# A change to a kernel

A Trainium2 kernel in raw Bass. Each change is traced through the code before it is run; then its result is given, and at the end why.

## The inputs

From the reference program:

~~~python
kernel_name = 'mk_vit_tower_d1_tok_img1024_r4_e47d9e'
~~~

The reference program's inputs, by name, type and shape:

~~~text
x: float32 [64, 3, 96, 96]
L0_tok_cls_token: float32 [1, 1, 256]
L0_tok_cls_pos_embedding: float32 [1, 1, 256]
L0_tok_ln1_g: float32 [768]
L0_tok_ln1_b: float32 [768]
L0_tok_W: float32 [768, 256]
L0_tok_bias: float32 [256]
L0_tok_ln2_g: float32 [256]
L0_tok_ln2_b: float32 [256]
L0_attn_Wqkv: float32 [256, 768]
L0_attn_bqkv: float32 [768]
L0_attn_Wout: float32 [256, 256]
L0_attn_bout: float32 [256]
L0_ffn_W1: float32 [1024, 256]
L0_ffn_b1: float32 [1024]
L0_ffn_W2: float32 [256, 1024]
L0_ffn_b2: float32 [256]
~~~

## The kernel

This version passes the check below. Parts that the changes do not touch are left out, as marked.

~~~python
from contextlib import ExitStack
import numpy as np
import concourse.bass as bass
from concourse import mybir
ALU = mybir.AluOpType
ACT = mybir.ActivationFunctionType
AX = mybir.AxisListType
F32 = mybir.dt.float32
BF16 = mybir.dt.bfloat16
B, CH, IMG, PS = 64, 3, 96, 16
HP = IMG // PS
TOK = HP * HP + 1
D = 256
NH, HD = 16, 16
F = 1024
PD = CH * PS * PS
KP = PD // 128
NT = B * TOK // 128
RL = B * TOK - 128 * NT
COLS = B * TOK
NG = (B + 2) // 3
K3 = 3 * TOK
PW = K3
HC = NH // 2
VROW = 2 * D
LAG = 9
HB = LAG - 3
EPS = 1e-5
MAGIC = 12582912.0
QB = 127.0
NW = F * D
CANVAS = 6 * COLS + (NT + 1) * PD
def shape_constants():
# ... lines 34 to 53 left out
    turn[64:K3] = np.roll(turn[64:K3], TOK, 0)
    return np.concatenate([np.eye(128), vmask, pmask, taken, patch, ~patch, hot, by_tile, pe, cos, sin, turn], 1).astype(np.float32)
FTAB = 128 + NH + 4 + 2 + 2 + TOK + NT + 1 + D
TURN = TOK + 255
NTAB = FTAB + 2 * TURN + 128
def live(t, n):
    return not isinstance(t, int) or 0 <= t < n
def steps(eng, body, first, last, end, begin=0):
    for s in range(begin, first):
        body(s, s % 2)
    with eng.Fori(first, last - 1, 2) as s:
        body(s, 0)
        body(s + 1, 1)
    for s in range(last, end):
        body(s, s % 2)
def vit_block(nc, a, out):
    with ExitStack() as ctx:
        def sb(name, shape, dt=F32):
            return ctx.enter_context(nc.sbuf_tensor(name, shape, dt))
        def sem(name):
            return ctx.enter_context(nc.semaphore(name))
# ... lines 75 to 94 left out
        PE_ROWS, QK_ROWS, O_ROWS = (0, D), (D, 3 * D), (3 * D, 4 * D)
# ... lines 96 to 114 left out
        vsc = nc.dram_tensor("vsc", (COLS + 16, VROW), F32, kind="Internal").ap()
        def carve(region, layout):
# ... lines 117 to 128 left out
            assert at <= region.shape[1], (at, region.shape)
            return made
        early = big[:, 0:6 * COLS]
        w_raw, offs, brow, bhi, bres, bmid = carve(early, [
# ... lines 133 to 136 left out
        GPX = 6 * PD
# ... lines 138 to 140 left out
        ps = ctx.enter_context(nc.psum_tensor("ps", [128, 8, 512], F32))
        names = (
# ... lines 143 to 147 left out
            "orow v_ready v_evac v_blank v_stored0 v_stored1 v_zero p_zero vb0 vb1 "
            "s_ready s_max s_sub s_exp s_tot s_rec s_norm p_turned4 p_turned5 p_evac4 p_evac5 "
            "o_ready o_canvas "
            "m_set z_ready r_sum r_stat r_aggr r_var r_rstd r_nmr r_norm r_amax r_rnd r_bias n_turned "
# ... lines 152 to 154 left out
        S = {n: sem(n) for n in names}
        ld_x = [sem(f"ld_x{t}") for t in range(NT + 1)]
        def cols(canvas, t, n):
            return canvas[:, :, bass.ds(128 * t, n)]
        def spread_row(v, n, parts=128):
            return bass.AP(v.tensor, v.offset, [[0, parts], [1, n]])
        def two(name, shape, dt=F32):
            return [sb(f"{name}{u}", shape, dt) for u in range(2)]
        xT = [front[:, KP * (D + 128 * u):KP * (D + 128 * (u + 1))].rearrange("p (k c) -> p k c", c=128) for u in range(2)]
        st = two("st", [128, 4, 6])
        mv = two("mv", [128, 4, 2])
        rs = two("rs", [128, 4])
        nmr = two("nmr", [128, 2])
        ymid = [back[:, D * (1 + u):D * (2 + u)] for u in range(2)]
        turned = sb("turned", [128, 2 * 128 * HB])
        hnT = turned[:, :].rearrange("p (k c) -> p k c", k=2)
        vt = two("vt", [128, 2, HC, 2, HD])
        hn = two("hn", [128, D])
        spun = sb("spun", [128, 4 * 512])
        qa, qb = ([spun[:, 512 * (v + u):512 * (v + u + 1)].rearrange("p (m c) -> p m c", m=2) for u in range(2)]
                  for v in (0, 2))
        qs = sb("qs", [128, 2, 256])
        pr = carve(front[:, :], 3 * [([NH, 64], F32)]) + [pr3]
        vb = [sb("vb0", [128, 3, D]), back[:, :].rearrange("p (i d) -> p i d", i=3)]
        mx, tot, rec = (two(name, [128, NH]) for name in ("mx", "tot", "rec"))
        pT0, = carve(turned[:, :], [([HC, PW], F32)])
        pT1, nT0, nT1, ob0, ob1 = carve(spun[:, :], [([HC, PW], F32)] + 2 * [([2, 128], BF16)] + 2 * [([D], F32)])
        pT, nT, ob = (pT0, pT1), (nT0, nT1), (ob0, ob1)
        def rows(t):
            return RL if isinstance(t, int) and t == NT else 128
        def war(eng, s, t, behind=2):
            if not isinstance(t, int) or t >= behind:
                eng.wait_ge(S[s], t - behind + 1)
        def apart(eng, s, n):
            eng.wait_ge(s, n)
            eng.sem_inc(S["apart"], 1)
        ps_xT = bass.AP(ps, 0, [[4096, 128], [128, KP], [1, 128]])
        ps_mean = ps[:, 6, 0:D]
        ps_off = ps[:, 7, 0:D]
        def ps_y(u):
            return ps[:, 2 + u, 0:D]
        ps_pos = ps[:, 4, 0:D]
        ps_hT = ps[:, 5, 0:D].rearrange("p (k c) -> p k c", k=2)
        ps_v = ps[:, 5, D:2 * D]
        def ps_qk(u):
            return ps[:, 6 + u % 2, :].rearrange("p (m c) -> p m c", m=2)
        def pair_cols(u):
            return min(256, COLS - 256 * (u // 2))
        def hn_canvas(t, n):
            return hnT[:, :, 128 * (t % HB):128 * (t % HB) + n]
        def images(p):
            return min(3, B - 3 * p)
        def score_rows(p):
            return 128 if images(p) == 3 else TOK
        def ps_s(p):
            return bass.AP(ps, 0, [[4096, score_rows(p)], [512, 4], [TOK, 4], [1, TOK]])
        ps_w = ps[:, 4, D:D + 2]
        def ps_pT(p, b):
            return bass.AP(ps, 512 * b, [[4096, 128], [128, 4], [1, TOK * images(p)]])
        def ps_out(u):
            return ps[:, 6 + u, 0:2 * PW].rearrange("p (m c) -> p m c", m=2)
        def token_pairs(p):
            return (PW * p + TOK * images(p) - 1) // 256 + 1
        ps_z = ps[:, 0, 0:D]
        ps_nT = ps[:, 1, 0:D].rearrange("p (k c) -> p k c", k=2)
        ps_f = bass.AP(ps, 1024, [[4096, 128], [1, F]])
        ps_n2T = bass.AP(ps, 2048, [[4096, 128], [128, 8], [1, 128]])
        def ps_e(u):
            return ps[:, 6 + u, 0:D]
        block = ctx.enter_context(nc.Block())
        @block.sync
        def _(sp):
            def load_x(t):
                n = rows(t)
                sp.dma_start(ximg[0:n, t, :], a["x"][128 * t:128 * t + n, :]).then_inc(ld_x[t], 16)
            w_rows = a["W"].rearrange("(k p) n -> p k n", p=128)
            sp.dma_start(w_raw[:, 0:3, :], w_rows[:, 0:3, :]).then_inc(S["ld_w0"], 16)
            sp.dma_start(w_raw[:, 3:6, :], w_rows[:, 3:6, :]).then_inc(S["ld_w1"], 16)
            sp.wait_ge(S["ld_w0"], 16)
            load_x(0)
            load_x(1)
            sp.wait_ge(S["ld_offs"], 16)
            load_x(2)
            load_x(3)
            sp.dma_start(w_o[:], a["Wo"].rearrange("(k p) n -> p k n", p=128)).then_inc(S["ld_o"], 16)
            sp.dma_start(offs[0:112, 4 * D:7 * D], spread_row(a["offsets"][4 * D:7 * D], 3 * D, 112)).then_inc(S["ld_rows"], 16)
            load_x(4)
            load_x(5)
            sp.dma_start(w_qk[:], a["Wqk"].rearrange("(k p) n -> p k n", p=128)).then_inc(S["ld_qk"], 16)
            load_x(6)
            sp.dma_start(w_v[:], a["Wv"].rearrange("(k p) n -> p k n", p=128)).then_inc(S["ld_v"], 16)
            load_x(7)
            sp.dma_start(tab[:, FTAB:NTAB], a["table"][:, FTAB:NTAB]).then_inc(S["ld_rot"], 16)
            load_x(8)
            sp.dma_start(wide[:, D:2 * D + F], spread_row(a["rows"][D:2 * D + F], D + F)).then_inc(S["ld_wide"], 16)
            for t in range(9, NT + 1):
                load_x(t)
            def store_values(t):
                n = 128 if t < NT else RL + 16
                sp.wait_ge(S["v_evac"], t + 1)
                sp.dma_start(vsc[128 * t:128 * t + n, :], vt[t % 2][0:n, :, :, :, :].rearrange("p e g a c -> p (e g a c)")
                             ).then_inc(S[f"v_stored{t % 2}"], 16)
            def load_values(p):
                if p < 2:
                    sp.wait_ge(S["v_zero"], p + 1)
                else:
                    sp.wait_ge(S["o_ready"], p - 1)
                k = images(p)
                for e in range(2):
                    src = bass.AP(vsc.tensor, PW * p * VROW + e * D, [[VROW, 48], [TOK * VROW, k], [1, D]])
                    sp.dma_start(vb[p % 2][64 * e:64 * e + 48, 0:k, :], src).then_inc(S[f"vb{p % 2}"], 16)
            for t in range(NT):
# ... lines 267 to 276 left out
            sp.wait_ge(S["v_stored0"], 16 * (NT // 2 + 1))
            for p in range(2, NG):
                load_values(p)
            flat_out = out.rearrange("b t d -> (b t) d")
# ... lines 281 to 287 left out
        def _(pe):
            def weight_means():
                pe.wait_ge(S["g1_done"], 1)
                for k in range(KP):
                    if k % 3 == 0:
                        pe.wait_ge(S[f"ld_w{k // 3}"], 16)
                    mm = pe.matmul(ps_mean, bass.AP(g1s, k, [[KP, 128], [0, 128]]), w_raw[:, k, :],
                                   start=(k == 0), stop=(k == KP - 1))
                mm.then_inc(S["mrow"], 1)
            def patch_offset():
                for k in range(KP):
                    mm = pe.matmul(ps_off, bass.AP(byp, k, [[2 * KP + 2, 128], [0, 128]]), w_raw[:, k, :],
                                   start=(k == 0), stop=(k == KP - 1))
                mm.then_inc(S["crow"], 1)
            def out_offset():
                pe.wait_ge(S["ld_o"], 16)
                for k in range(2):
                    mm = pe.matmul(ps[0:K3, 7, 0:D], bass.AP(byp, 2 * KP + k, [[2 * KP + 2, 128], [0, K3]]),
                                   w_o[:, k, :], start=(k == 0), stop=(k == 1))
                mm.then_inc(S["orow"], 1)
            def add_rows(dst, t, which, only=False):
                a0, a1 = which
                return pe.matmul(dst, hot[:, bass.ds(128 * t, rows(t))], pos_rows[:, a0:a1], start=only, stop=True)
            def turn_pixels(t):
                pe.wait_ge(ld_x[t], 16)
                if t == 0:
                    pe.wait_ge(S["ld_tab"], 16)
                war(pe, "x_evac", t, 1)
                n = rows(t)
                for k in range(KP):
                    mm = pe.transpose(ps_xT[:, k, 0:n], ximg[0:n, t, 128 * k:128 * k + 128], ident[0:n, 0:n])
                mm.then_inc(S["x_turned"], 1)
            def patch_product(t):
                pe.wait_ge(S["x_evac"], t + 1)
                war(pe, "y_scaled", t)
                n, dst = rows(t), ps_y(t % 2)
                for k in range(KP):
                    if t == 0:
                        pe.wait_ge(S["wg_done"], k + 1)
                    mm = pe.matmul(dst[0:n, :], xT[t % 2][:, k, 0:n], w_in[:, k, :], start=(k == 0),
                                   stop=(k == KP - 1))
                mm.then_inc(S["y_ready"], 1)
            def position_rows(t):
                if t == 0:
                    pe.wait_ge(S["b_done"], 1)
                pe.wait_ge(S["hot_done"], max(1, min(t, 16)))
                war(pe, "h_ready", t, 1)
                add_rows(ps_pos[0:rows(t), :], t, PE_ROWS, only=True).then_inc(S["pos_ready"], 1)
            def value_product(t):
                pe.wait_ge(S["h_canvas"], min(t + HB - 1, NT + 1))
                war(pe, "v_evac", t, 1)
                if t == 0:
                    pe.wait_ge(S["ld_v"], 16)
                n = rows(t)
                for k in range(2):
                    mm = pe.matmul(ps_v[0:n, :], hn_canvas(t, n)[:, k, :], w_v[:, k, :], start=(k == 0), stop=(k == 1))
                mm.then_inc(S["v_ready"], 1)
            def turn_h(t):
                pe.wait_ge(S["h_norm"], t + 1)
                war(pe, "h_canvas", t, 1)
                war(pe, "v_evac", t, HB)
                n = rows(t)
                for k in range(2):
                    mm = pe.transpose(ps_hT[:, k, 0:n], hn[t % 2][0:n, 128 * k:128 * k + 128], ident[0:n, 0:n])
                mm.then_inc(S["h_turned"], 1)
            def qk_product(u):
                j, half = u // 2, u % 2
                pe.wait_ge(S["h_canvas"], min(2 * j + 2, NT + 1))
                war(pe, "qk_rot", u)
                if u == 0:
                    pe.wait_ge(S["ld_qk"], 16)
# ... lines 359 to 364 left out
                                  start=(k == 0), stop=False)
                    c0 += QK_ROWS[0]
                    mm = pe.matmul(dst[:, m, 0:n], pos_rows[:, c0:c0 + 128], hot[:, 256 * j:256 * j + n],
                                   start=False, stop=True)
                mm.then_inc(S["qk_ready"], 1)
            def weight_total():
                pe.wait_ge(S["w_abs"], 2)
                pe.wait_ge(S["h_ready"], NT + 1)
                pe.matmul(ps_w, onesf[:, :], wabs[:, :], start=True, stop=True).then_inc(S["w_tot"], 1)
            def early_step(s):
                turn_pixels(s)
                patch_product(s - 1)
                if s == 5:
                    out_offset()
                if live(s - 4, NT + 1):
                    turn_h(s - 4)
                if live(s - 2, NT + 1):
                    position_rows(s - 2)
            def patch_step(s):
                if live(s - 1, NT + 1):
                    patch_product(s - 1)
                if live(s, NT + 1):
                    turn_pixels(s)
                if live(s - LAG, NT + 2):
                    qk_product(s - LAG)
                if live(s - LAG, NT + 1):
                    value_product(s - LAG)
                if live(s - 4, NT + 1):
                    turn_h(s - 4)
                if live(s - 2, NT + 1):
                    position_rows(s - 2)
                if s == NT + LAG:
                    weight_total()
            pe.wait_ge(S["cset"], 1)
            for i in range(9):
                pe.matmul(ps[:, 7, 0:128], onesf[:, :], onesf[:, :], start=True, stop=True)
            weight_means()
            turn_pixels(0)
            patch_offset()
            for s in range(1, LAG):
                early_step(s)
            for s in range(LAG, NT + LAG - 1):
                patch_step(s)
            def scores(p):
                pe.wait_ge(S["q_canvas"], token_pairs(p))
                pe.wait_ge(S["qk_canvas"], token_pairs(p))
                war(pe, "s_sub", p, 1)
                def product(q, i, row0, token0, n):
                    a, c, r0 = PW * p, q // 2, q % 2 * 64
                    rhs = bass.AP(big, qkT[r0:r0 + 64, 2 + c, a + TOK * i:a + TOK * i + TOK].offset,
                                  [[CANVAS, 64], [2 * COLS, 4], [1, TOK]])
                    dst = ps[row0:row0 + n, q, 0:4 * TOK]
                    return pe.matmul(dst.rearrange("p (j t) -> p j t", j=4),
                                     qkT[r0:r0 + 64, c, a + token0:a + token0 + n], rhs, start=True, stop=True)
                for c in range(2):
                    both = (2 * c, 2 * c + 1)
                    if images(p) == 3:
                        for q in both:
                            product(q, 1, 0, 0, 64)
                            product(q, 1, 64, TOK - 10, 64)
                        for q in both:
                            product(q, 2, 64, 2 * TOK, TOK)
                            mm = product(q, 0, 0, 0, TOK)
                    else:
                        for q in both:
                            mm = product(q, 0, 0, 0, TOK)
                mm.then_inc(S["s_ready"], 1)
            def turn_probs(p):
                if p == 0:
                    pe.wait_ge(S["ld_rot"], 16)
                    pe.wait_ge(S["w_rc"], 1)
                pe.wait_ge(S["s_norm"], p + 1)
                n = score_rows(p)
                flat = pr[p % 4][:, :, :].rearrange("p h t -> p (h t)")
                for b in (4, 5):
                    war(pe, f"p_evac{b}", p, 1)
                    for g in range(4):
                        at0 = 2 * 64 * (4 * (b - 4) + g)
                        mm = pe.transpose(ps[:, b, 128 * g:128 * g + n], flat[0:n, at0:at0 + 128],
                                          (in_order if n == 128 else ident)[0:n, 0:n])
                    mm.then_inc(S[f"p_turned{b}"], 1)
            def attend(p):
                war(pe, "o_canvas", p)
                if p < 2:
                    pe.wait_ge(S["qk_rot"], NT + 1 + p)
                pe.wait_ge(S["p_evac4"], p + 1)
                pe.wait_ge(S["p_evac5"], p + 1)
                pe.wait_ge(S[f"vb{p % 2}"], 32 * (p // 2 + 1))
                for m in range(2):
                    for i in range(images(p)):
                        for c in range(4):
                            g = 4 * m + c
                            mm = pe.matmul(ps_out(p % 2)[32 * c:32 * c + 32, m, TOK * i:TOK * i + TOK],
                                           vb[p % 2][:, i, 2 * HD * g:2 * HD * g + 2 * HD],
                                           pT[p % 2][:, g, TOK * i:TOK * i + TOK], start=True, stop=True)
                mm.then_inc(S["o_ready"], 1)
            def attention_step(s):
                scores(s)
                attend(s - 4)
                turn_probs(s - 3)
            pe.wait_ge(S["y_scaled"], NT + 1)
            scores(0)
            patch_step(NT + LAG - 1)
            scores(1)
            patch_step(NT + LAG)
            scores(2)
            patch_step(NT + LAG + 1)
            scores(3)
            pe.wait_ge(S["h_ready"], NT + 1)
            pe.wait_ge(S["v_evac"], NT + 1)
            turn_probs(0)
            for s in range(4, NG):
                attention_step(s)
            pe.wait_ge(S["ld_o"], 16)
            def out_product(t):
                pe.wait_ge(S["o_canvas"], min(NG, (128 * t + 127) // PW + 1))
                war(pe, "r_sum", t, 1)
                n = rows(t)
                for k in range(2):
                    pe.matmul(ps_z[0:n, :], qkT[:, k, 128 * t:128 * t + n], w_o[:, k, :], start=(k == 0), stop=False)
                add_rows(ps_z[0:n, :], t, O_ROWS).then_inc(S["z_ready"], 1)
            def turn_n(t):
                pe.wait_ge(S["r_rnd"], t + 1)
                war(pe, "n_evac", t, 1)
                n = rows(t)
                for k in range(2):
                    mm = pe.transpose(ps_nT[:, k, 0:n], hn[t % 2][0:n, 128 * k:128 * k + 128], ident[0:n, 0:n])
                mm.then_inc(S["n_turned"], 1)
            def up(t):
                pe.wait_ge(S["n_evac"], t + 1)
                war(pe, "f_sum", t, 1)
                n = rows(t)
                for j in range(2):
                    for k in range(2):
                        mm = pe.matmul(ps_f[0:n, 512 * j:512 * j + 512], nT[t % 2][:, k, 0:n],
                                       w1t[:, k, 512 * j:512 * j + 512], start=(k == 0), stop=(k == 1))
                mm.then_inc(S["f_ready"], 1)
            def turn_hidden(t):
                pe.wait_ge(S["f_rnd"], t + 1)
                war(pe, "f_evac", t, 1)
                n = rows(t)
                for k in range(8):
                    mm = pe.transpose(ps_n2T[:, k, 0:n], hd[t % 3][0:n, 128 * k:128 * k + 128], ident[0:n, 0:n])
                mm.then_inc(S["f_turned"], 1)
            def down(t):
                pe.wait_ge(S["f_evac"], t + 1)
                war(pe, "e_out", t)
                n = rows(t)
                for k in range(8):
                    mm = pe.matmul(ps_e(t % 2)[0:n, :], n2T[t % 2][:, k, 0:n], w2t[:, k, :], start=(k == 0),
                                   stop=(k == 7))
                mm.then_inc(S["e_ready"], 1)
            def ffn_step(s):
                if live(s, NT + 1):
                    out_product(s)
                if live(s - 3, NT + 1):
                    turn_n(s - 3)
                if live(s - 8, NT + 1):
                    down(s - 8)
                if live(s - 6, NT + 1):
                    turn_hidden(s - 6)
                if live(s - 3, NT + 1):
                    up(s - 3)
            pe.wait_ge(S["s_sub"], NG)
            out_product(0)
            attend(NG - 4)
            turn_probs(NG - 3)
            out_product(1)
            attend(NG - 3)
            turn_probs(NG - 2)
            out_product(2)
            attend(NG - 2)
            turn_probs(NG - 1)
            pe.wait_ge(S["w_done"], 4)
            ffn_step(3)
            attend(NG - 1)
            for s in range(4, NT + 9):
                ffn_step(s)
        @block.vector
        def _(v):
            v.memset(onesf[:, :], 1.0).then_inc(S["cset"], 1)
            v.memset(nhalf[:, :], -0.5).then_inc(S["cset"], 1)
            v.memset(ones_c[:, :], 1.0)
            v.memset(steps_of[:, :, :], 1.0)
            v.memset(less_magic[:, :], -MAGIC)
            v.memset(magic[:, :], MAGIC).then_inc(S["m_set"], 1)
            def htile(t):
                return h[:, :, :].rearrange("p t d -> p (t d)")[:, bass.ds(D * t, D)]
            def pixel_stats(t):
                v.wait_ge(ld_x[t], 16)
                n = rows(t)
                for j in range(2):
                    v.bn_stats(st[t % 2][0:n, j, :], ximg[0:n, t, PD // 2 * j:PD // 2 * (j + 1)]
                               ).then_inc(S["x_stat"], 1)
            def pixel_mean(t):
                v.wait_ge(S["x_stat"], 2 * t + 2)
                n = rows(t)
                v.bn_aggr(mv[t % 2][0:n, 0, :], st[t % 2][0:n, 0:2, :]).then_inc(S["x_aggr"], 1)
            def pixel_var(t):
                v.wait_ge(S["x_aggr"], t + 1)
                n = rows(t)
                v.tensor_scalar(rs[t % 2][0:n, 0:1], mv[t % 2][0:n, 0, 1:2], EPS, None, ALU.add
                                ).then_inc(S["x_var"], 1)
            def y_scale(t):
                v.wait_ge(S["y_ready"], t + 1)
                v.wait_ge(S["x_rstd"], t + 1)
                if t == 0:
                    v.wait_ge(S["y_off"], 1)
                n = rows(t)
                v.scalar_tensor_tensor(out=ymid[t % 2][0:n, :], in0=ps_y(t % 2)[0:n, :], scalar=rs[t % 2][0:n, 0:1],
                                       in1=yoff[0:n, :], op0=ALU.mult, op1=ALU.add).then_inc(S["y_scaled"], 1)
            def y_stats(t):
                v.wait_ge(S["y_scaled"], t + 1)
                n = rows(t)
                v.bn_stats(st[t % 2][0:n, 2, :], ymid[t % 2][0:n, :]).then_inc(S["y_stat"], 1)
            def y_mean(t):
                v.wait_ge(S["y_stat"], t + 1)
                n = rows(t)
                v.bn_aggr(mv[t % 2][0:n, 1, :], st[t % 2][0:n, 2, :]).then_inc(S["y_aggr"], 1)
            def y_var(t):
                v.wait_ge(S["y_aggr"], t + 1)
                n = rows(t)
                v.tensor_scalar(rs[t % 2][0:n, 1:2], mv[t % 2][0:n, 1, 1:2], EPS, None, ALU.add
                                ).then_inc(S["y_var"], 1)
            def y_centre(t):
                n = rows(t)
                v.scalar_tensor_tensor(out=ymid[t % 2][0:n, :], in0=ymid[t % 2][0:n, :], scalar=mv[t % 2][0:n, 1, 0:1],
                                       in1=g2[0:n, :], op0=ALU.subtract, op1=ALU.mult).then_inc(S["y_mid"], 1)
            def h_first(t):
                v.wait_ge(S["y_rstd"], t + 1)
                v.wait_ge(S["y_mid"], t + 1)
                v.wait_ge(S["pos_ready"], t + 1)
                n = rows(t)
                v.scalar_tensor_tensor(out=h[0:n, t, :], in0=ymid[t % 2][0:n, :], scalar=rs[t % 2][0:n, 1:2],
                                       in1=ps_pos[0:n, :], op0=ALU.mult, op1=ALU.add).then_inc(S["h_ready"], 1)
            def h_stats(t):
                v.wait_ge(S["h_ready"], t + 1)
                n = rows(t)
                v.bn_stats(st[t % 2][0:n, 3, :], h[0:n, t, :]).then_inc(S["h_stat"], 1)
            def h_mean(t):
                v.wait_ge(S["h_stat"], t + 1)
                war(v, "h_norm", t)
                n = rows(t)
                v.bn_aggr(mv[t % 2][0:n, 2, :], st[t % 2][0:n, 3, :]).then_inc(S["h_aggr"], 1)
            def h_var(t):
                v.wait_ge(S["h_aggr"], t + 1)
                n = rows(t)
                v.tensor_scalar(rs[t % 2][0:n, 2:3], mv[t % 2][0:n, 2, 1:2], EPS, None, ALU.add
                                ).then_inc(S["h_var"], 1)
            def tcol(o):
                return tab[0:K3, o:o + 1]
            def leave_out(out, part, less, src):
                return v.scalar_tensor_tensor(out=out, in0=part, scalar=tcol(taken_o + less), in1=src,
                                              op0=ALU.mult, op1=ALU.add)
            qo, py = slice(D, 4 * D), slice(0, D)
# ... lines 620 to 625 left out
            for k in range(KP):
                v.scalar_tensor_tensor(out=w_in[:, k, :], in0=w_raw[:, k, :], scalar=g1[:, k:k + 1], in1=ps_mean,
                                       op0=ALU.mult, op1=ALU.subtract).then_inc(S["wg_done"], 1)
            pixel_stats(1)
            pixel_mean(1)
# ... lines 631 to 650 left out
            def table_of(o, u):
                return bass.AP(tab, o + 256 * (u // 2) % TOK, [[NTAB, 128], [0, 2], [1, pair_cols(u)]])
            def rotate_cos(u):
                v.wait_ge(S["qk_ready"], u + 1)
                if u >= 2:
                    v.wait_ge(S["qk_canvas" if u % 2 else "q_canvas"], u // 2)
                n = pair_cols(u)
                if u == 0:
                    v.wait_ge(S["ld_rot"], 16)
                v.tensor_tensor(qa[u % 2][:, :, 0:n], ps_qk(u)[:, :, 0:n], table_of(cos_o, u), ALU.mult)
            def exchange(u):
                war(v, "qk_sin", u, 1)
                n = pair_cols(u)
                v.stream_shuffle(qs[:, :, 0:n], ps_qk(u)[:, :, 0:n],
                                 [HD * (j // HD) + 2 * (j % 8) + 1 - j % HD // 8 for j in range(32)]
                                 ).then_inc(S["qk_rot"], 1)
            def rotate_sin(u):
                v.wait_ge(S["qk_rot"], u + 1)
                n = pair_cols(u)
                v.tensor_tensor(qb[u % 2][:, :, 0:n], qs[:, :, 0:n], table_of(sin_o, u), ALU.mult
                                ).then_inc(S["qk_sin"], 1)
            v.wait_ge(S["ld_g2"], 16)
            def weight_scales():
                v.wait_ge(S["w_tot"], 1)
                v.tensor_scalar(wsc[:, :], ps_w, 1.0 / NW, EPS, ALU.mult, ALU.max).then_inc(S["w_sc"], 1)
                v.wait_ge(S["w_sc"], 1)
                v.reciprocal(wrc[:, :], wsc[:, :]).then_inc(S["w_rc"], 1)
            def patch_step(s):
                if live(s - 3, NT + 1):
                    h_first(s - 3)
                if live(s - LAG - 1, NT + 2):
                    rotate_cos(s - LAG - 1)
                if live(s - 3, NT + 1):
                    h_stats(s - 3)
                if live(s - LAG - 1, NT + 2):
                    exchange(s - LAG - 1)
                if live(s - 3, NT + 1):
                    h_mean(s - 3)
                if live(s - 2, NT + 1) and s > 2:
                    y_scale(s - 2)
                if live(s - 3, NT + 1):
                    h_var(s - 3)
                if live(s - LAG - 1, NT + 2):
                    rotate_sin(s - LAG - 1)
                if s == NT + LAG + 1:
                    weight_scales()
                if live(s - 1, NT + 1) and s > 2:
                    pixel_stats(s - 1)
                if live(s - 2, NT + 1) and s > 2:
                    y_stats(s - 2)
                if live(s - 1, NT + 1) and s > 2:
                    pixel_mean(s - 1)
                if live(s - 2, NT + 1) and s > 2:
                    y_mean(s - 2)
                    y_var(s - 2)
                if live(s - 1, NT + 1) and s > 2:
                    pixel_var(s - 1)
                if live(s - 2, NT + 1):
                    y_centre(s - 2)
            for s in range(2, NT + LAG):
                patch_step(s)
                if s == 5:
                    v.wait_ge(S["ld_rows"], 16)
                    v.wait_ge(S["orow"], 1)
                    v.tensor_tensor(qko[:, 2 * D:3 * D], ps[0:K3, 7, 0:D], qko[:, 2 * D:3 * D], ALU.add).then_inc(S["bmix"], 1)
                if s == 6:
                    v.wait_ge(S["b_hi"], 2)
                    leave_out(bres[0:K3, qo], bhi[0:K3, qo], 0, qko).then_inc(S["b_res"], 1)
                if s == 8:
                    v.wait_ge(S["b_mid"], 2)
                    leave_out(pos_rows[:, qo], bmid[0:K3, qo], 1, bres[0:K3, qo]).then_inc(S["b_done"], 1)
            def soften(p):
                u, n = p % 2, score_rows(p)
                v.wait_ge(S["s_ready"], p + 1)
                v.tensor_reduce(mx[u][0:n, :].rearrange("p (r h) -> p r h", r=4), ps_s(p), AX.X, ALU.max
                                ).then_inc(S["s_max"], 1)
                v.wait_ge(S["s_max"], p + 1)
                war(v, "p_turned5", p, 4)
                v.tensor_tensor(pr[p % 4][0:n, :, 0:TOK].rearrange("p (r h) t -> p r h t", r=4), ps_s(p),
                                mx[u][0:n, :].rearrange("p (r h) -> p r h", r=4).unsqueeze(3)
                                .to_broadcast([n, 4, 4, TOK]), ALU.subtract).then_inc(S["s_sub"], 1)
            def totals(p):
                u, n = p % 2, score_rows(p)
                v.wait_ge(S["s_exp"], p + 1)
                v.tensor_reduce(tot[u][0:n, :], pr[p % 4][0:n, :, 0:TOK], AX.X, ALU.add).then_inc(S["s_tot"], 1)
                v.wait_ge(S["s_tot"], p + 1)
                war(v, "s_norm", p)
                v.reciprocal(rec[u][0:n, :], tot[u][0:n, :]).then_inc(S["s_rec"], 1)
            v.wait_ge(S["p_zero"], 1)
            soften(0)
            patch_step(NT + LAG)
            totals(0)
            soften(1)
            patch_step(NT + LAG + 1)
            totals(1)
            soften(2)
            patch_step(NT + LAG + 2)
            for s in range(3, NG):
                soften(s)
                totals(s - 1)
            totals(NG - 1)
            def residual(t):
                v.wait_ge(S["z_ready"], t + 1)
                n = rows(t)
                v.tensor_tensor(h[0:n, t, :], ps_z[0:n, :], h[0:n, t, :], ALU.add).then_inc(S["r_sum"], 1)
            def token_stats(t):
                v.wait_ge(S["r_sum"], t + 1)
                n = rows(t)
                v.bn_stats(st[t % 2][0:n, 0, :], h[0:n, t, :]).then_inc(S["r_stat"], 1)
            def token_mean(t):
                v.wait_ge(S["r_stat"], t + 1)
                war(v, "r_norm", t)
                n = rows(t)
                v.bn_aggr(mv[t % 2][0:n, 3, :], st[t % 2][0:n, 0, :]).then_inc(S["r_aggr"], 1)
            def largest(x, c, src, t, j, before):
                v.wait_ge(S[before], t + 1)
                n = rows(t)
                v.tensor_reduce(sc[j % 8][0:n, c:c + 1], src[0:n, :], AX.X, ALU.max, apply_absolute_value=True
                                ).then_inc(S[f"{x}_amax"], 1)
            def step_sizes(j):
                if j <= NT:
                    v.wait_ge(S["r_amax"], j + 1)
                if j >= 3:
                    v.wait_ge(S["f_amax"], j - 2)
                v.tensor_scalar(sc[j % 8][:, 2:4], sc[j % 8][:, 0:2], EPS, 1.0 / QB, ALU.max, ALU.mult
                                ).then_inc(S["q_xs"], 1)
            def steps_per_unit(j):
                v.wait_ge(S["q_xs"], j + 1)
                v.reciprocal(sc[j % 8][:, 4:6], sc[j % 8][:, 2:4]).then_inc(S["q_rc"], 1)
            def hidden_sum(t):
                if t == 0:
                    v.wait_ge(S["ld_wide"], 16)
                v.wait_ge(S["f_ready"], t + 1)
                v.wait_ge(S["q_dsc"], t + 1)
                war(v, "f_turned", t, 3)
                n = rows(t)
                v.scalar_tensor_tensor(out=hd[t % 3][0:n, :], in0=ps_f[0:n, :], scalar=sc[t % 8][0:n, 6:7],
                                       in1=fb1[0:n, :], op0=ALU.mult, op1=ALU.add).then_inc(S["f_sum"], 1)
            def finish(t):
                u = t % 2
                v.wait_ge(S["e_ready"], t + 1)
                v.wait_ge(S["r_bias"], t + 1)
                v.wait_ge(S["q_dsc"], t + 4)
                if t >= 2:
                    v.wait_ge(S[f"stored{u}"], 8 * (t - u))
                n = rows(t)
                v.scalar_tensor_tensor(out=ob[u][0:n, :], in0=ps_e(u)[0:n, :], scalar=sc[(t + 3) % 8][0:n, 7:8],
                                       in1=h[0:n, t, :], op0=ALU.mult, op1=ALU.add).then_inc(S["e_out"], 1)
# ... lines 799 to 830 left out
        def _(act):
# ... lines 832 to 838 left out
            def pixels_out(t):
                act.wait_ge(S["x_turned"], t + 1)
                war(act, "y_ready", t)
                n = rows(t)
                act.activation(xT[t % 2][:, :, 0:n], ps_xT[:, :, 0:n], ACT.Copy).then_inc(S["x_evac"], 1)
            def h_normal(t):
                act.wait_ge(S["h_nmr"], t + 1)
                war(act, "h_turned", t)
                n = rows(t)
                act.activation(hn[t % 2][0:n, :], h[0:n, t, :], ACT.Identity, bias=nmr[t % 2][0:n, 1:2],
                               scale=rs[t % 2][0:n, 2:3]).then_inc(S["h_norm"], 1)
            def h_out(t):
                act.wait_ge(S["h_turned"], t + 1)
                if t >= HB:
                    act.wait_ge(S["v_ready"], ((t - HB) | 1) + 1)
                n = rows(t)
                act.activation(hn_canvas(t, n), ps_hT[:, :, 0:n], ACT.Copy).then_inc(S["h_canvas"], 1)
            def values_out(t):
                act.wait_ge(S["v_ready"], t + 1)
                act.wait_ge(S["h_turned"], min(t + HB, NT + 1))
                if t < 2:
                    act.wait_ge(S["v_blank"], 1)
                else:
                    act.wait_ge(S[f"v_stored{t % 2}"], 16 * (t // 2))
                n = rows(t)
                act.activation(bass.AP(vt[t % 2], 0, [[VROW, n], [D + HD, 2], [2 * HD, HC], [1, HD]]),
                               ps_v[0:n, :].rearrange("p (g e d) -> p e g d", e=2, d=HD), ACT.Copy
                               ).then_inc(S["v_evac"], 1)
            def keys_out(j):
                act.wait_ge(S["qk_sum"], j + 1)
                n = pair_cols(2 * j)
                at0 = 256 * j
                act.wait_ge(S["x_stat"], 2 * ((3 * COLS + at0 + n - 1) // PD) + 2)
                for e in range(4):
                    ins = act.activation(qkT[:, 2 + 2 * e:4 + 2 * e, at0:at0 + n], qa[1][:, :, 0:n], ACT.Copy,
                                         scale=tab[:, pmask_o + e:pmask_o + e + 1])
                ins.then_inc(S["qk_canvas"], 1)
# ... lines 876 to 879 left out
                    h_out(s - 5)
                if live(s - LAG - 1, NT + 1):
                    values_out(s - LAG - 1)
                if live(s - 3, NT + 1):
                    h_normal(s - 3)
                if live(s - LAG - 2, NT + 2) and (s - LAG) % 2:
                    keys_out((s - LAG - 2) // 2)
                if live(s, NT + 1) and s >= LAG:
                    pixels_out(s)
            pixels_out(0)
            pixels_out(1)
            qo, py = slice(D, 4 * D), slice(0, D)
            act.wait_ge(S["bmix"], 3)
            act.activation(bhi[0:K3, py], brow[0:K3, :], ACT.Copy).then_inc(S["b_hi"], 1)
            act.wait_ge(S["b_res"], 1)
            act.activation(bmid[0:K3, py], bres[0:K3, py], ACT.Copy).then_inc(S["b_mid"], 1)
            pixels_out(2)
            for s in range(3, NT + LAG):
                patch_step(s)
                if s == 5:
                    act.wait_ge(S["bmix"], 4)
                    act.activation(bhi[0:K3, qo], qko, ACT.Copy).then_inc(S["b_hi"], 1)
                if s == 7:
                    act.wait_ge(S["b_res"], 2)
                    act.activation(bmid[0:K3, qo], bres[0:K3, qo], ACT.Copy).then_inc(S["b_mid"], 1)
                if s == NT + 5:
                    act.wait_ge(S["ld_f1"], 16)
                    act.activation(w1t[:, :, :], w1[:, :, :], ACT.Abs, accum_out=wabs[:, 0:1]).then_inc(S["w_abs"], 1)
                if s == NT + 7:
                    act.wait_ge(S["ld_f2"], 16)
                    act.activation(w2t[:, :, :], w2[:, :, :], ACT.Abs, accum_out=wabs[:, 1:2]).then_inc(S["w_abs"], 1)
            def attended_out(p):
                act.wait_ge(S["o_ready"], p + 1)
                n = TOK * images(p)
                act.activation(qkT[:, 0:2, PW * p:PW * p + n], ps_out(p % 2)[:, :, 0:n], ACT.Copy
                               ).then_inc(S["o_canvas"], 1)
            def probs_out(p):
                war(act, "o_ready", p)
                if p == 1:
                    act.wait_ge(S["qk_canvas"], NT // 2 + 1)
                for b in (4, 5):
                    act.wait_ge(S[f"p_turned{b}"], p + 1)
                    g0 = 4 * (b - 4)
                    act.activation(pT[p % 2][:, g0:g0 + 4, 0:TOK * images(p)], ps_pT(p, b), ACT.Copy
                                   ).then_inc(S[f"p_evac{b}"], 1)
            def exponentials(p):
                act.wait_ge(S["s_sub"], p + 1)
                x = pr[p % 4][0:score_rows(p), :, 0:TOK]
                act.activation(x, x, ACT.Exp, scale=HD ** -0.5).then_inc(S["s_exp"], 1)
            def attention_step(s):
                attended_out(s - 4)
                probs_out(s - 3)
                exponentials(s)
            exponentials(0)
            patch_step(NT + LAG)
            exponentials(1)
            patch_step(NT + LAG + 1)
            exponentials(2)
            probs_out(0)
            patch_step(NT + LAG + 2)
            exponentials(3)
            patch_step(NT + LAG + 3)
            for s in range(4, NG):
                attention_step(s)
            act.preload_act_table(ACT.Gelu)
            for p in range(NG - 4, NG - 2):
                attended_out(p)
                probs_out(p + 1)
            attended_out(NG - 2)
            act.wait_ge(S["m_set"], 1)
            def n_out(t):
                act.wait_ge(S["n_turned"], t + 1)
                war(act, "f_ready", t)
                n = rows(t)
                act.activation(nT[t % 2][:, :, 0:n], ps_nT[:, :, 0:n], ACT.Identity, bias=less_magic[:, :]
                               ).then_inc(S["n_evac"], 1)
            def gelu(t):
                act.wait_ge(S["f_sum"], t + 1)
                n = rows(t)
                act.activation(hd[t % 3][0:n, :], hd[t % 3][0:n, :], ACT.Gelu).then_inc(S["f_gelu"], 1)
            def hidden_rounded(t):
                act.wait_ge(S["q_rc"], t + 4)
                n = rows(t)
                act.activation(hd[t % 3][0:n, :], hd[t % 3][0:n, :], ACT.Identity, bias=magic[0:n, :],
                               scale=sc[(t + 3) % 8][0:n, 5:6]).then_inc(S["f_rnd"], 1)
            def hidden_out(t):
                act.wait_ge(S["f_turned"], t + 1)
                war(act, "e_ready", t)
                n = rows(t)
                act.activation(n2T[t % 2][:, :, 0:n], ps_n2T[:, :, 0:n], ACT.Identity, bias=less_magic[:, :]
                               ).then_inc(S["f_evac"], 1)
            def ffn_step(s):
                if live(s - 2, NT + 1):
                    gelu(s - 2)
                if live(s - 3, NT + 1):
                    hidden_rounded(s - 3)
                if live(s - 4, NT + 1):
                    hidden_out(s - 4)
                if live(s, NT + 1):
                    n_out(s)
            probs_out(NG - 1)
            ffn_step(0)
            attended_out(NG - 1)
            for s in range(1, NT + 5):
                ffn_step(s)
        @block.gpsimd
        def _(pool):
            pool.wait_ge(S["cset"], 2)
            def inverse_root(i, t, u, ready, done):
                pool.wait_ge(S[ready], t + 1)
                n = rows(t)
                pool.tensor_tensor(rs[u][0:n, i:i + 1], rs[u][0:n, i:i + 1], nhalf[0:n, :], ALU.pow
                                   ).then_inc(S[done], 1)
            def add_rotated(u):
                pool.wait_ge(S["qk_sin"], u + 1)
                if u == 0:
                    pool.wait_ge(S["b_done"], 2)
                n = pair_cols(u)
                at0 = 256 * (u // 2)
                if u % 2 == 0:
                    pool.tensor_tensor(qkT[:, 0:2, at0:at0 + n], qa[0][:, :, 0:n], qb[0][:, :, 0:n], ALU.add
                                       ).then_inc(S["q_canvas"], 1)
                else:
                    pool.tensor_tensor(qa[1][:, :, 0:n], qa[1][:, :, 0:n], qb[1][:, :, 0:n], ALU.add
                                       ).then_inc(S["qk_sum"], 1)
            def leave_class(t):
                pool.wait_ge(S["y_root"], t + 1)
                n = rows(t)
                pool.tensor_tensor(rs[t % 2][0:n, 1:2], rs[t % 2][0:n, 1:2], tab[0:n, tile_o + t:tile_o + t + 1],
                                   ALU.mult).then_inc(S["y_rstd"], 1)
            def shift(i, c, t, ready, done):
                pool.wait_ge(S[ready], t + 1)
                n = rows(t)
                pool.tensor_scalar(nmr[t % 2][0:n, i:i + 1], mv[t % 2][0:n, c, 0:1], rs[t % 2][0:n, c:c + 1], -1.0,
                                   ALU.mult, ALU.mult).then_inc(S[done], 1)
            def patch_step(s):
                if live(s - 3, NT + 1):
                    inverse_root(2, s - 3, (s - 3) % 2, "h_var", "h_rstd")
                    shift(1, 2, s - 3, "h_rstd", "h_nmr")
                if live(s - LAG - 1, NT + 2):
                    add_rotated(s - LAG - 1)
                if live(s - 2, NT + 1):
                    inverse_root(1, s - 2, s % 2, "y_var", "y_root")
                    leave_class(s - 2)
                if live(s - 1, NT + 1) and s > 2:
                    inverse_root(0, s - 1, (s - 1) % 2, "x_var", "x_rstd")
            def hot_columns(b0, b1):
                pool.tensor_scalar(hot[:, TOK * b0:TOK * b1].rearrange("p (b t) -> p b t", t=TOK),
                                   bass.AP(tab, hot_o, [[NTAB, K3], [0, b1 - b0], [1, TOK]]), 1.0, None, ALU.mult
                                   ).then_inc(S["hot_done"], 1)
            for t in range(2):
# ... lines 1031 to 1041 left out
            def ternary(j):
                i, part, c = j // 6, j % 6 // 2, j % 2
                wf, wt = ((w1[:, c, :], w1t[:, c, :]), (w2[:, 4 * c:4 * c + 4, :], w2t[:, 4 * c:4 * c + 4, :]))[i]
                if part == 0:
                    pool.wait_ge(S["w_rc"], 1)
                    pool.tensor_scalar(wf, wf, wrc[:, i:i + 1], MAGIC, ALU.mult, ALU.add).then_inc(S["w_q"], 1)
                if part == 1:
                    pool.wait_ge(S["w_q"], 4 * i + c + 1)
                    pool.tensor_scalar(wf, wf, -MAGIC, 1.0, ALU.add, ALU.mult).then_inc(S["w_q"], 1)
                if part == 2:
                    pool.wait_ge(S["w_q"], 4 * i + c + 3)
                    pool.tensor_scalar(wt, wf, 1.0, -1.0, ALU.min, ALU.max).then_inc(S["w_done"], 1)
            def normalise(p):
                u, n = p % 2, score_rows(p)
                pool.wait_ge(S["s_rec"], p + 1)
                x = pr[p % 4][0:n, :, 0:TOK]
                pool.tensor_tensor(x, x, rec[u][0:n, :].unsqueeze(2).to_broadcast([n, NH, TOK]), ALU.mult
                                   ).then_inc(S["s_norm"], 1)
            patch_step(NT + 3)
            pool.wait_ge(S["y_scaled"], NT + 1)
            for u in range(4):
                ins = pool.memset(pr[u][:, :, TOK:64], 0.0)
                if u == 1:
                    patch_step(NT + 4)
# ... lines 1066 to 1077 left out
            patch_step(NT + LAG + 2)
            for p in range(2, NG - 1):
                normalise(p)
                if p <= 13:
                    ternary(p - 2)
            pool.wait_ge(S["ld_wide"], 16)
            def add_down_offset(t):
                pool.wait_ge(S["r_norm"], t + 1)
                n = rows(t)
                pool.tensor_tensor(h[0:n, t, :], h[0:n, t, :], fb2[0:n, :], ALU.add).then_inc(S["r_bias"], 1)
            def token_shift(t):
                pool.wait_ge(S["r_rstd"], t + 1)
                war(pool, "r_norm", t)
                n = rows(t)
                pool.tensor_scalar(nms[t % 2][0:n, :], mv[t % 2][0:n, 3, 0:1], rs[t % 2][0:n, 3:4], -1.0,
                                   ALU.mult, ALU.mult).then_inc(S["r_nmr"], 1)
            def tokens_normal(t):
                pool.wait_ge(S["r_nmr"], t + 1)
                war(pool, "n_turned", t)
                n = rows(t)
                pool.tensor_scalar(hn[t % 2][0:n, :], h[0:n, t, :], rs[t % 2][0:n, 3:4], nms[t % 2][0:n, :],
                                   ALU.mult, ALU.add).then_inc(S["r_norm"], 1)
            def tokens_rounded(t):
                pool.wait_ge(S["q_rc"], t + 1)
                n = rows(t)
                pool.tensor_scalar(hn[t % 2][0:n, :], hn[t % 2][0:n, :], sc[t % 8][0:n, 4:5], MAGIC,
                                   ALU.mult, ALU.add).then_inc(S["r_rnd"], 1)
            def token_var(t):
                pool.wait_ge(S["r_aggr"], t + 1)
                n = rows(t)
                pool.tensor_scalar(rs[t % 2][0:n, 3:4], mv[t % 2][0:n, 3, 1:2], EPS, None, ALU.add
                                   ).then_inc(S["r_var"], 1)
            def rescale(j):
                pool.wait_ge(S["q_xs"], j + 1)
                pool.tensor_tensor(sc[j % 8][:, 6:8], sc[j % 8][:, 2:4], wsc[:, :], ALU.mult).then_inc(S["q_dsc"], 1)
# ... lines 1113 to 1125 left out
            ffn_step(0)
            normalise(NG - 1)
            for s in range(1, NT + 5):
                ffn_step(s)
_IN = (("x", (B * TOK, PD)), ("table", (128, NTAB)), ("W", (PD, D)),
       ("by_partition", (128, 2 * KP + 2)), ("offsets", (7 * D,)), ("rows", (2 * D + F,)),
       ("Wqk", (D, 2 * D)), ("Wv", (D, D)), ("Wo", (D, D)), ("W1", (D, F)), ("W2", (F, D)))
def kernel(x, L0_tok_cls_token, L0_tok_cls_pos_embedding, L0_tok_ln1_g, L0_tok_ln1_b, L0_tok_W, L0_tok_bias,
# ... lines 1134 to 1138 left out
    def by_partition(v):
        return np.asarray(v).reshape(-1, 128).T
    def qk_columns(v):
        v = np.asarray(v)
        lead = v.shape[:-1]
        heads = v.reshape(lead + (3, NH, HD))[..., 0:2, :, :]
        return heads.reshape(lead + (2 * D,))
    x = np.asarray(x)
    patches = np.zeros((B, TOK, PD), x.dtype)
# ... lines 1148 to 1161 left out
    for name, shape in _IN:
        feed[f"in_{name}"] = np.ascontiguousarray(arrays[name])
        args[name] = nc.dram_tensor(f"in_{name}", shape, _mybir.dt.float32, kind="ExternalInput").ap()
    out = nc.dram_tensor("out", (B, TOK, D), _mybir.dt.float32, kind="ExternalOutput").ap()
    vit_block(nc, args, out)
    r = _run(nc, [feed], core_ids=[0])
    return r.results[0]["out"]
~~~

## The check

Each version is built for the chip and then run in the instruction-level simulator with its race detector on. The run must end, and the outputs must be finite and agree with the reference within bounds. A version can fail by a data race, a semaphore race, a deadlock, NaN or inf, wrong values, a read of memory that it has not written, or a refusal by the build. The simulator fills memory that was never written with NaN and refuses most reads of bytes that still belong to an earlier tile.

## Change 1, to the kernel above

~~~diff
--- before.py
+++ after.py
@@ -206,8 +206,8 @@
             return min(3, B - 3 * p)
         def score_rows(p):
             return 128 if images(p) == 3 else TOK
-        def ps_s(p):
-            return bass.AP(ps, 0, [[4096, score_rows(p)], [512, 4], [TOK, 4], [1, TOK]])
+        def ps_s(p, c):
+            return bass.AP(ps, 1024 * c, [[4096, score_rows(p)], [512, 2], [TOK, 4], [1, TOK]])
         ps_w = ps[:, 4, D:D + 2]
         def ps_pT(p, b):
             return bass.AP(ps, 512 * b, [[4096, 128], [128, 4], [1, TOK * images(p)]])
@@ -408,7 +408,6 @@
             def scores(p):
                 pe.wait_ge(S["q_canvas"], token_pairs(p))
                 pe.wait_ge(S["qk_canvas"], token_pairs(p))
-                war(pe, "s_sub", p, 1)
                 def product(q, i, row0, token0, n):
                     a, c, r0 = PW * p, q // 2, q % 2 * 64
                     rhs = bass.AP(big, qkT[r0:r0 + 64, 2 + c, a + TOK * i:a + TOK * i + TOK].offset,
@@ -418,6 +417,8 @@
                                      qkT[r0:r0 + 64, c, a + token0:a + token0 + n], rhs, start=True, stop=True)
                 for c in range(2):
                     both = (2 * c, 2 * c + 1)
+                    if p:
+                        pe.wait_ge(S["s_sub"], 2 * p - 1 + c)
                     if images(p) == 3:
                         for q in both:
                             product(q, 1, 0, 0, 64)
@@ -428,7 +429,7 @@
                     else:
                         for q in both:
                             mm = product(q, 0, 0, 0, TOK)
-                mm.then_inc(S["s_ready"], 1)
+                    mm.then_inc(S["s_ready"], 1)
             def turn_probs(p):
                 if p == 0:
                     pe.wait_ge(S["ld_rot"], 16)
@@ -525,7 +526,7 @@
                     turn_hidden(s - 6)
                 if live(s - 3, NT + 1):
                     up(s - 3)
-            pe.wait_ge(S["s_sub"], NG)
+            pe.wait_ge(S["s_sub"], 2 * NG)
             out_product(0)
             attend(NG - 4)
             turn_probs(NG - 3)
@@ -721,14 +722,16 @@
                     leave_out(pos_rows[:, qo], bmid[0:K3, qo], 1, bres[0:K3, qo]).then_inc(S["b_done"], 1)
             def soften(p):
                 u, n = p % 2, score_rows(p)
-                v.wait_ge(S["s_ready"], p + 1)
-                v.tensor_reduce(mx[u][0:n, :].rearrange("p (r h) -> p r h", r=4), ps_s(p), AX.X, ALU.max
-                                ).then_inc(S["s_max"], 1)
-                v.wait_ge(S["s_max"], p + 1)
+                quads = mx[u][0:n, :].rearrange("p (c q h) -> p c q h", c=2, h=4)
+                probs = pr[p % 4][0:n, :, 0:TOK].rearrange("p (c q h) t -> p c q h t", c=2, h=4)
+                for c in range(2):
+                    v.wait_ge(S["s_ready"], 2 * p + 1 + c)
+                    v.tensor_reduce(quads[:, c], ps_s(p, c), AX.X, ALU.max).then_inc(S["s_max"], 1)
                 war(v, "p_turned5", p, 4)
-                v.tensor_tensor(pr[p % 4][0:n, :, 0:TOK].rearrange("p (r h) t -> p r h t", r=4), ps_s(p),
-                                mx[u][0:n, :].rearrange("p (r h) -> p r h", r=4).unsqueeze(3)
-                                .to_broadcast([n, 4, 4, TOK]), ALU.subtract).then_inc(S["s_sub"], 1)
+                for c in range(2):
+                    v.wait_ge(S["s_max"], 2 * p + 1 + c)
+                    v.tensor_tensor(probs[:, c], ps_s(p, c), quads[:, c].unsqueeze(3).to_broadcast([n, 2, 4, TOK]),
+                                    ALU.subtract).then_inc(S["s_sub"], 1)
             def totals(p):
                 u, n = p % 2, score_rows(p)
                 v.wait_ge(S["s_exp"], p + 1)
@@ -923,7 +926,7 @@
                     act.activation(pT[p % 2][:, g0:g0 + 4, 0:TOK * images(p)], ps_pT(p, b), ACT.Copy
                                    ).then_inc(S[f"p_evac{b}"], 1)
             def exponentials(p):
-                act.wait_ge(S["s_sub"], p + 1)
+                act.wait_ge(S["s_sub"], 2 * p + 2)
                 x = pr[p % 4][0:score_rows(p), :, 0:TOK]
                 act.activation(x, x, ACT.Exp, scale=HD ** -0.5).then_inc(S["s_exp"], 1)
             def attention_step(s):
~~~

### Trace

1. The hunks, in order.
- `ps_s(p, c)`: the four-bank view becomes a two-bank view at offset `1024 * c`; PSUM banks 0 to 3.
- `scores`: `war(pe, "s_sub", p, 1)` is removed from the head.
- `scores`: `pe.wait_ge(S["s_sub"], 2 * p - 1 + c)` is added per half when `p > 0`.
- `scores`: `then_inc(S["s_ready"], 1)` moves into the `c` loop, two increments per group.
- PE tail: the `s_sub` wait becomes `2 * NG`.
- `soften`: two reduces and two subtractions; touches `mx`, `pr`, `s_ready`, `s_max`, `s_sub`.
- `exponentials`: the `s_sub` wait becomes `2 * p + 2`.

2. Constants. TOK = 37, COLS = 2368, NT = 18, RL = 64, NG = 22, K3 = 111. `images(21)` = 1, so `score_rows(21)` = 37; every earlier group has 128 rows. A partition of `ps` holds 8 × 512 = 4096 elements.

3. Does `ps_s(p, c)` cover what half c writes? Offset 1024c with `[512, 2]` gives banks 0, 1 for c = 0 and 2, 3 for c = 1. The inner dims span 4 × 37 = 148 columns. `product` writes `ps[row0:row0 + n, q, 0:4 * TOK]` for q in `(2 * c, 2 * c + 1)`. With three images, `product(q, 1, 0, 0, 64)` and `product(q, 1, 64, TOK - 10, 64)` cover partitions 0 to 127; for p = 21, 37 rows are written and 37 read. Every byte read is written in the same half.

4. Head order. `"p (c q h)"` with c = 2, h = 4 and 16 heads gives q = 2, flat index 8c + 4q + h. The old index was 4r + h with r the bank; bank 2c + q gives the same number. `quads[:, c]` is [n, 2, 4], `probs[:, c]` and `ps_s` are [n, 2, 4, 37], the broadcast matches. Each subtraction has one PSUM tensor input and one SBUF input, all starting at partition 0, fp32, three free dims. The operands are legal for VectorE.

5. Is `s_ready` a sound signal? It sits on the last matmul of each half: `product(q, 0, 0, 0, TOK)` for q = 2c + 1, in both branches. The Trainium skill, "PSUM — Partial Sum Buffer", states that matmuls start and complete in program order, and that the increment belongs on the producing instruction, as here. After half c of group p the count is 2p + 1 + c: 1, 2 for p = 0; 21, 22 for p = 10; 43, 44 for p = 21. The vector waits ask for exactly these, and PE alone increments.

6. Reduce to subtraction on VectorE. The order is reduce 0, reduce 1, subtract 0, subtract 1. The Trainium skill, "VectorE: DVE Perf Modes", warns that a same-engine read after write needs a semaphore. `v.wait_ge(S["s_max"], 2 * p + 1 + c)` supplies it: for p = 10, 21 after reduce 0 and 22 after reduce 1. The two reduces write columns 0:8 and 8:16 of `mx[u]`; the two subtractions write heads 0:8 and 8:16 of `pr`. No overlap.

7. Can reduce (p, c) overwrite `mx[u]` under subtraction (p − 2, c)? It waits on `s_ready` ≥ 2p + 1 + c, raised by matmuls that waited for `s_sub` ≥ 2p − 1 + c. That is subtraction (p − 1, c), above the count 2p − 3 + c of group p − 2. Ordered through PE.

8. Can PE overwrite banks under a reader? `s_sub` reaches 2(p − 1) + 1 + c = 2p − 1 + c when subtraction (p − 1, c) completes: p = 1 waits 1, 2; p = 10 waits 19, 20; p = 21 waits 41, 42. That subtraction itself waited for reduce (p − 1, c). While PE writes banks 0, 1 for group p, VectorE may read banks 2, 3 for group p − 1, and the reverse for the reduces. The PSUM page makes collisions a matter of bank and quadrant; these are different banks.

9. What went with the removed `war`? It asked `s_sub` ≥ p before the first matmul, so half 0 used to follow the whole subtraction p − 1. Now half 0 follows only subtraction (p − 1, 0). Half 1 follows count 2p, the full group. `attend(s - 4)` and `turn_probs(s - 3)` are issued after both waits of `scores(s)`, so they keep the old order. For `scores(1)` to `scores(3)` the same holds for the following `patch_step`, whose live work there (`qk_product`, `value_product`, `weight_total`) uses banks 4 to 7. Half 0 also reads `qkT`, guarded by the unchanged canvas waits.

10. Earlier users of banks 0 to 3. `ps_xT` (banks 0, 1) and `ps_y` (banks 2, 3) are closed by `pe.wait_ge(S["y_scaled"], NT + 1)` before `scores(0)`: `y_scale(18)` follows `patch_product(18)`, which waited for `x_evac` ≥ 19. Later users: `ps_z`, `ps_nT`, `ps_f` follow `pe.wait_ge(S["s_sub"], 2 * NG)` = 44, the last subtraction.

11. `pr` slots. `war(v, "p_turned5", p, 4)` still precedes both subtractions: p = 10 waits for 7, the transposes of group 6 in slot 2. `exponentials(p)` waits 2p + 2: 2, 22, 44, both halves done before the in-place Exp over all 16 heads. `v.wait_ge(S["p_zero"], 1)` stays before `soften(0)`.

12. Can a count be met by a different increment? Two increments per group now come from adjacent instructions. Reduce 1 cannot stand in for reduce 0, nor subtraction 1 for 0, if VectorE retires in order; the PSUM page gives its queue as strict FIFO, and it is the sole incrementer of `s_max` and `s_sub`. No clears are printed. The counts stay at 44 or below.

13. Deadlock? `soften(p)` needs both halves of `scores(p)` before its first subtraction; those need `soften(p - 1)`. `soften(p)` needs `turn_probs(p - 4)`, issued in step p − 1 on PE, which needs `s_norm` from `totals(p - 4)`, earlier on VectorE. Every new wait is met at or before the point where its old counterpart was met, so no cycle forms.

14. The bodies of `carve`, `ffn_step`, `patch_step` and `qk_product` are partly left out; all printed uses of `s_ready`, `s_max`, `s_sub` and `ps_s` are rescaled, and the unseen lines are not guessed at.

15. No fault was found. The riskiest new access is the half-0 matmul write to banks 0, 1 while VectorE still subtracts from banks 2, 3; `pe.wait_ge(S["s_sub"], 2 * p - 1 + c)` closes it per bank pair. The arithmetic is unchanged. The version is expected to pass.

Verdict before the run: it passes the check (chance of passing: 90 in 100).

### Result

The version passed the check.

## Why change 1 passed

A near version failed with a data race:

~~~text
PsumBankConflict: PSUM bank conflict (core 0): PE WRITE(ps) and the earlier DVE READ(ps) both use PSUM bank 0, partitions 0-31, and nothing orders them: the earlier instruction is DVE instruction #456 and engine PE is only synchronized with DVE instructions through #453.
Prior Instruction I-3882 : DVE TensorReduce wait:S[s_ready]>=43 out=[dt.float32@mx1_set:[[16, 37], [1, 8]]] in=[dt.float32@ps_set:[[4096, 37], [512, 2], [37, 4], [1, 37]]] op=AluOpType.max axis=AxisListType.X  update:S[s_max]++1
[cut]
~~~

From that version to this one:

~~~diff
--- before.py
+++ after.py
@@ -527,5 +527,5 @@
                 if live(s - 3, NT + 1):
                     up(s - 3)
-            pe.wait_ge(S["s_sub"], NG)
+            pe.wait_ge(S["s_sub"], 2 * NG)
             out_product(0)
             attend(NG - 4)
~~~

The change makes `s_sub` rise twice per group, so it ends at 2 × 22 = 44, and every wait on it has to be rescaled. The easiest one to miss stands far from `scores`: the wait before `out_product(0)`, whose matmuls write `ps_z = ps[:, 0, 0:D]` in bank 0, a bank that `ps_s(p, 0)` reads.

`pe.wait_ge(S["s_sub"], 2 * NG)` holds PE until the last subtraction of group 21 has completed, and that subtraction follows both reduces through `s_max`.

The near version kept `NG` = 22, which suffices only at one increment per group. With two, 22 is reached after group 10, and `scores(21)` has already waited for 42, so the wait adds nothing. The message names the reader: the reduce with `wait:S[s_ready]>=43`, that is 2 × 21 + 1, half 0 of group 21, over 37 partitions. The PE writer's line is cut; in the printed PE order the first write to bank 0 after `scores(21)` is the first matmul of `out_product(0)`.

The rule comes from the Trainium skill, "PSUM — Partial Sum Buffer", and the message agrees: two engines on one bank and quadrant need a semaphore between them. On a chip the near version could collide or overwrite scores (not run).

The trace in hindsight. Step 10 decided it: it tied the later users of banks 0 to 3, `ps_z` among them, to `pe.wait_ge(S["s_sub"], 2 * NG)` = 44, the line whose old value breaks the near version. Step 8 closed the reuse of each bank pair between groups with the right counts. Step 15 named the half-0 write as the riskiest access; the near run points to the tail wait instead.

Two steps hold false words, and neither touches the verdict. Step 9 puts a `patch_step` after `scores(3)`; the `patch_step` calls follow `scores(0)` to `scores(2)`, and `scores(3)` is followed by two waits and `turn_probs(0)`. Step 13 has `s_norm` come from `totals` on VectorE; `normalise` on GpSimd raises it, after the `s_rec` that `totals` raises.

Step 9 rested in part on `qk_product`, partly left out, for its banks. The pass shows, for the simulator only, that the lines step 14 could not see cause no fault.

To carry over. When a change alters how often a semaphore is incremented per trip, list every wait on that name and recompute its value, including the single wait after the loop that hands the PSUM banks to the next phase. A stale smaller value is met early and does not cover the increments after it.
